# A change to a kernel

A Trainium2 kernel in Tile. Each change is traced through the code before it is run; then its result is given, and at the end why.

## The kernel

This version passes the check below. Parts that the changes do not touch are left out, as marked.

~~~python
import math
from contextlib import ExitStack, nullcontext
import concourse.bass as bass
import concourse.tile as tile
from concourse import mybir
from concourse._compat import with_exitstack
from concourse.masks import make_identity
F32 = mybir.dt.float32
BF16 = mybir.dt.bfloat16
I32 = mybir.dt.int32
AF = mybir.ActivationFunctionType
ALU = mybir.AluOpType
AX = mybir.AxisListType
PSUM = bass.MemoryType.PSUM
P = 128
B = 2
S = 1024
T = B * S
D = 128
NT = T // P
NTB = S // P
CH = 512
# ... lines 23 to 30 left out
L2_DI, L2_DS, L2_DC = 256, 16, 4
# ... lines 32 to 37 left out
def mm(c, out, lhsT, rhs, start=True, stop=True):
    c.nc.tensor.matmul(out, lhsT, rhs, start=start, stop=stop)
# ... lines 40 to 44 left out
def tt(c, out, a, b, op):
    c.nc.vector.tensor_tensor(out, a, b, op)
# ... lines 47 to 54 left out
    c.ident = cp.tile([P, P], F32, tag="ident", name="ident")
# ... lines 56 to 107 left out
    c.cols = {}
    loaded = []
    for n, rows in enumerate((rows1, rows2)):
# ... lines 111 to 113 left out
        at = 0
# ... lines 115 to 126 left out
        for n, (rt, rows, total) in enumerate(loaded):
            pt = ps.tile([P, total], F32, tag="mm", name=f"rows_ps{n}")
# ... lines 129 to 136 left out
def layernorm(c, sb, ps, r, out, n, eps, g=None, b=None, tag="ln", tags=("ln_sq", "ln_fac"), ptag="mm"):
    nc = c.nc
    xc = ps.tile([P, n], F32, tag=ptag, name=f"{tag}_xc")
# ... lines 140 to 146 left out
    nc.scalar.activation(fac, fac, AF.Exp, scale=-0.5)
# ... lines 148 to 152 left out
def layernorm_all(c, x, out, eps, name):
    tc = c.tc
    with tc.tile_pool(name=f"{name}_sb", bufs=2) as sb, tc.tile_pool(name=f"{name}_ps", bufs=3, space=PSUM) as ps:
        for b in range(B):
            layernorm(c, sb, ps, x[:, b * S : (b + 1) * S], out[:, b * S : (b + 1) * S], S, eps, tag=f"{name}{b}")
def transpose_cols(c, ps, out, rows, name, tag="tr"):
    E = rows.shape[2]
    for q in range(NT // 4):
        pt = ps.tile([E, CH], F32, tag=tag, name=f"{name}_t{q}")
# ... lines 162 to 164 left out
def softmax_last(c, sb, x, name):
    nc = c.nc
    _, A, E = x.shape
# ... lines 168 to 175 left out
def first_max(c, sb, x, name):
    nc = c.nc
    _, A, E = x.shape
# ... lines 179 to 183 left out
    first = sb.tile([P, A], F32, tag=f"{name}_f", name=f"{name}_f")
# ... lines 185 to 192 left out
def top_two(c, sb, p, name):
    _, A, E = p.shape
    m1, oh1 = first_max(c, sb, p, f"{name}_1")
    rest = sb.tile([P, A, E], F32, tag=f"{name}_rest", name=f"{name}_rest")
    c.nc.vector.scalar_tensor_tensor(rest, oh1, -4.0, p, ALU.mult, ALU.add)
    m2, oh2 = first_max(c, sb, rest, f"{name}_2")
# ... lines 199 to 201 left out
    E, nf = w1.shape[0], F // P
    for e in range(E):
        w1t = sb.tile([P, F], F32, tag="w1", name=f"{name}_w1_{e}", bufs=4)
        nc.sync.dma_start(w1t, w1[e])
        w2t = sb.tile([P, nf, D], F32, tag="w2", name=f"{name}_w2_{e}", bufs=4)
# ... lines 207 to 220 left out
def split3(c, wk, x, out, name, bufs=2, rtag="split_r", p=P):
# ... lines 222 to 224 left out
    rest = wk.tile([p, n], F32, tag=rtag, name=f"{name}_r", bufs=bufs)
# ... lines 226 to 228 left out
def l0_mha(c, w, xT, xnT, r, again=False):
    nc, tc = c.nc, c.tc
    HG, HD, NP, NR = 4, 8, 3, 75
    NG = L0_NHEAD // HG
    HT = NTB // 2
    LEAD = 24
    scale = 1.0 / math.sqrt(D // L0_NHEAD)
    with ExitStack() as es:
        wp = es.enter_context(tc.tile_pool(name="mha_w", bufs=1))
        wk = es.enter_context(tc.tile_pool(name="mha_wk", bufs=2))
        dp = es.enter_context(tc.tile_pool(name="mha_d", bufs=1, space=bass.MemoryType.DRAM))
        ps = es.enter_context(tc.tile_pool(name="mha_ps", bufs=3, space=PSUM))
# ... lines 241 to 248 left out
            pt = ps.tile([P, CH], F32, tag="mm", name=f"pt{q}")
# ... lines 250 to 284 left out
            pt = ps.tile([P, 3, D], F32, tag="mm", name="pt_w")
# ... lines 286 to 295 left out
            xc = ps.tile([P, CH], F32, tag="mm", name=f"n0_xc{tag}")
# ... lines 297 to 302 left out
            var = ps.tile([P, CH], F32, tag="mm", name=f"n0_var{tag}")
# ... lines 304 to 312 left out
                pq = ps.tile([P, CH], F32, tag="mm", name=f"pq{b}_{o}_{a}")
# ... lines 314 to 320 left out
                x3 = wk.tile([P, NP, CH], BF16, tag="x3", name=f"x3{b}_{o}_{a}", bufs=4)
# ... lines 322 to 334 left out
            pv = ps.tile([P, 4, D], F32, tag="mm", name=f"pv{b}_{g}")
# ... lines 336 to 351 left out
            pt2 = ps.tile([P, NG, D], F32, tag="mm", name="pt_wo")
# ... lines 353 to 387 left out
            sc = ps.tile([P, S], F32, tag="mm", name=f"sc{m}")
# ... lines 389 to 399 left out
            pm = ps.tile([NP * HG, CH], BF16, tag="mm", name=f"pm{s}_{h}")
# ... lines 401 to 414 left out
        def finish(b, h, osb, step):
            tag = f"{b}_{h}"
            cs = slice(h * CH, (h + 1) * CH)
            sums = ps.tile([16, CH], F32, tag="mm", name=f"sums{tag}")
# ... lines 419 to 429 left out
                    rb = ps.tile([P, 2, CH], F32, tag="mm", name=f"rb{tag}_{g}")
# ... lines 431 to 434 left out
            def project():
                po = ps.tile([P, CH], F32, tag="mm", name=f"po{tag}")
                for g in range(NG):
                    mm(c, po, woT[:, g, :], osb[:, g, cs], g == 0, g == NG - 1)
                at = slice(b * S + h * CH, b * S + (h + 1) * CH)
                nc.vector.scalar_tensor_tensor(r[:, at], po, c.cols["m_ob"], xnT[:, at], ALU.add, ALU.add)
# ... lines 441 to 458 left out
        with tc.manual_schedule(engines={mybir.EngineType.PE}):
# ... lines 460 to 471 left out
            for m in range(LEAD + n_max):
# ... lines 473 to 475 left out
                if n >= 0:
# ... lines 477 to 480 left out
                    cs = slice(h * CH, (h + 1) * CH)
# ... lines 482 to 485 left out
                    st = ps.tile([P, 2 * CH], F32, tag="mm", name=f"st{n}")
# ... lines 487 to 542 left out
    c.slots = {}
    for name, cap in MOE_CAP.items():
        n = (MOE_E[name] * cap + P) // P
        c.slots[name] = {}
# ... lines 547 to 553 left out
def token_rows(c, sb, ps, xT, name):
    nc = c.nc
    rows = sb.tile([P, NT, D], F32, tag="rows", name=f"{name}_rows")
    for q in range(NT // 4):
        pt = ps.tile([P, CH], F32, tag="q", name=f"{name}_pr{q}")
# ... lines 559 to 563 left out
def places(c, sb, ps, ohs, cap, name, all_or_none):
    nc = c.nc
    K, E = len(ohs), ohs[0].shape[2]
    used = ohs[0]
    if K > 1:
        used = sb.tile([P, NT, E], F32, tag="used", name=f"{name}_used")
        tt(c, used, ohs[0], ohs[1], ALU.add)
    uf = used.rearrange("p t e -> p (t e)")
    pr = ps.tile([P, 2, CH // 2], F32, tag="q", name=f"{name}_rank")
    mm(c, pr[:, 0, : NT * E], c.not_before, uf)
    mm(c, pr[:, 1, : NT * E], c.ones, uf)
    less, tot = (pr[:, n, : NT * E].rearrange("p (t e) -> p e t", e=E) for n in range(2))
# ... lines 576 to 586 left out
    if all_or_none:
# ... lines 588 to 590 left out
    else:
        mask = sb.tile([P, E, NT], F32, tag="sums", name=f"{name}_mask")
        nc.vector.tensor_scalar(mask, incl, cap - 0.5, None, ALU.is_lt)
    nc.vector.scalar_tensor_tensor(incl, bcast_last(c.iota[:, :E], NT), float(cap), incl, ALU.mult, ALU.add)
    spare = sb.tile([P, 1], F32, tag="spare", name=f"{name}_spare")
    nc.vector.tensor_scalar(spare, c.row_of, float(E * cap), None, ALU.add)
    nc.vector.scalar_tensor_tensor(incl, incl, spare, mask, ALU.subtract, ALU.mult)
    nc.vector.tensor_scalar(incl, incl, spare, None, ALU.add)
    pos = sb.tile([P, K, NT], F32, tag="pos", name=f"{name}_pos")
    for k, oh in enumerate(ohs):
        pick = sb.tile([P, NT, E], F32, tag="pick", name=f"{name}_pick{k}")
        tt(c, pick, oh, incl.rearrange("p e t -> p t e"), ALU.mult)
        nc.vector.tensor_reduce(pos[:, k, :], pick, AX.X, ALU.add)
# ... lines 604 to 610 stand in the diff
    R = cap // P
    xs, ys = c.slots[name]["x"], c.slots[name]["y"]
    rows = token_rows(c, sb, ps, xT, name)
    pos, count, keep = places(c, sb, ps, ohs, cap, name, all_or_none)
    if all_or_none:
        for k, oh in enumerate(ohs):
            tt(c, oh, oh, bcast_mid(keep, NT), ALU.mult)
            kept = sb.tile([P, NT], F32, tag="kept", name=f"{name}_kept{k}")
            nc.vector.tensor_reduce(kept, oh, AX.X, ALU.add)
            tt(c, gates[k], gates[k], kept, ALU.mult)
    else:
        over = sb.tile([P, 1], F32, tag="over", name=f"{name}_over")
        nc.vector.tensor_reduce(over, count, AX.X, ALU.max)
        n = int(name[1])
        nc.vector.tensor_scalar(c.bad[:, n : n + 1], over, cap + 0.5, None, ALU.is_gt)
    yield
    for t in range(NT):
        for k in range(K):
# ... lines 629 to 655 stand in the diff
            for f in range(nf):
# ... lines 657 to 681 stand in the diff
    combT = sb.tile([E, T], F32, tag="combT", name=f"{name}_combT")
    b2t = sb.tile([E, D], F32, tag="b2", name=f"{name}_b2d")
    nc.sync.dma_start(b2t, b2)
    for oh, g in zip(ohs, gates):
        tt(c, oh, oh, bcast_last(g, E), ALU.mult)
    if len(ohs) > 1:
        tt(c, ohs[0], ohs[0], ohs[1], ALU.add)
    if keep is not None:
        tt(c, ohs[0], ohs[0], bcast_mid(keep, NT), ALU.mult)
    transpose_cols(c, ps, combT, ohs[0], name, tag="q")
    with tc.tile_pool(name=f"{name}_acc", bufs=1, space=PSUM) as pa, tc.tile_pool(name=f"{name}_pd", bufs=1, space=PSUM) as pd:
        acc = [pa.tile([P, CH], F32, tag=f"acc{ch}", name=f"{name}_acc{ch}") for ch in range(NCH)]
        for ch in range(NCH):
            mm(c, acc[ch], b2t, combT[:, ch * CH : (ch + 1) * CH], True, False)
        experts(c, sb, pd, acc, xT, w1, w2, b1, combT, F, func, name, out_chunk)
def l0_attn(c, w, xnT, xT):
    nc, tc = c.nc, c.tc
    with tc.tile_pool(name="a0_w", bufs=2) as wp, tc.tile_pool(name="a0", bufs=2) as sb, tc.tile_pool(
        name="a0_y", bufs=1
    ) as yp, tc.tile_pool(name="a0_ps", bufs=3, space=PSUM) as ps:
        y = [xnT[:, b * S : (b + 1) * S] for b in range(B)]
        NF = L0_F // P
        for l in range(L0_LAYERS):
# ... lines 705 to 711 left out
            def col(key, l=l):
                return c.cols[key][:, l : l + 1]
            def elu1(pq, bias, out, ksum, tag):
                e = sb.tile([P, S], F32, tag="e", name=f"a0_e{tag}")
                nc.scalar.activation(e, pq, AF.Exp, bias=bias)
# ... lines 717 to 719 left out
            Q, woc, ob = [None] * B, [None] * B, [None] * B
            lns = [None] * B
            for b in range(B):
                tag = f"{l}_{b}"
                pk = ps.tile([P, S], F32, tag="mm", name=f"a0_pk{tag}")
                mm_wide(c, pk, wqkvo[:, 1, :], y[b])
                K = sb.tile([P, S], F32, tag="K", name=f"a0_K{tag}")
                ksum = sb.tile([P, 1], F32, tag="ksum", name=f"a0_ksum{tag}")
                elu1(pk, col("bk"), K, ksum, f"k{tag}")
                pv = ps.tile([P, S], F32, tag="mm", name=f"a0_pv{tag}")
# ... lines 730 to 732 left out
                pq = ps.tile([P, S], F32, tag="mm", name=f"a0_pq{tag}")
# ... lines 734 to 744 left out
                pb = ps.tile([P, 1], F32, tag="mm", name=f"a0_pb{tag}")
# ... lines 746 to 748 left out
            yield
            for b in range(B):
                nc.scalar.activation(Q[b], Q[b], AF.Ln, scale=lns[b], bias=c.tiny)
            r = [None] * B
            for b in range(B):
                nc.scalar.activation(Q[b], Q[b], AF.Tanh, scale=0.5)
                pa = ps.tile([P, S], F32, tag="mm", name=f"a0_pa{l}_{b}")
                mm_wide(c, pa, woc[b], Q[b])
                r[b] = sb.tile([P, S], F32, tag="r", name=f"a0_r{l}_{b}")
                nc.scalar.activation(r[b], pa, AF.Gelu_apprx_tanh, bias=ob[b])
                tt(c, r[b], r[b], y[b], ALU.add)
            yield
            x1 = [None] * B
            for b in range(B):
                x1[b] = sb.tile([P, S], F32, tag="x1", name=f"a0_x1{l}_{b}")
                layernorm(c, sb, ps, r[b], x1[b], S, 1e-6, col("ln1_s"), col("ln1_b"), tag=f"a0_n1{l}_{b}")
            for b in range(B):
                yield
                h = sb.tile([P, NF, S], F32, tag="h", name=f"a0_h{l}_{b}")
                for f in range(NF):
                    ph = ps.tile([P, S], F32, tag="mm", name=f"a0_ph{l}_{b}_{f}")
                    mm_wide(c, ph, wf1[:, f * P : (f + 1) * P], x1[b])
                    nc.scalar.activation(
                        h[:, f, :], ph, AF.Gelu_apprx_tanh, bias=c.cols["bf1"][:, 4 * l + f : 4 * l + f + 1]
                    )
                pf = ps.tile([P, S], F32, tag="mm", name=f"a0_pf{l}_{b}")
                for f in range(NF):
                    mm_wide(c, pf, wf2[:, f, :], h[:, f, :], f == 0, f == NF - 1)
                r[b] = sb.tile([P, S], F32, tag="r", name=f"a0_r2{l}_{b}")
                nc.scalar.activation(r[b], pf, AF.Gelu_apprx_tanh, bias=col("bf2"))
                tt(c, r[b], r[b], x1[b], ALU.add)
            for b in range(B):
                y[b] = yp.tile([P, S], F32, tag=f"y{b}", name=f"a0_y{l}_{b}")
                layernorm(c, sb, ps, r[b], y[b], S, 1e-6, col("ln2_s"), col("ln2_b"), tag=f"a0_n2{l}_{b}")
# ... lines 783 to 791 stand in the diff
def l0_experts(c, w, sb, ps, x, x1, r, general):
    nc, cols = c.nc, c.cols
    for ch in range(NCH):
        cs = slice(ch * CH, (ch + 1) * CH)
        layernorm(c, sb, ps, r[:, cs], x1[:, cs], CH, 1e-5, cols["m_ln1_g"], cols["m_ln1_b"], tag=f"n0a{ch}", ptag="q")
        yield
    ohs, gates = l0_route(c, w, sb, ps, x1)
    yield
    def out_chunk(ch, acc):
        cs = slice(ch * CH, (ch + 1) * CH)
        tt(c, r[:, cs], x1[:, cs], acc, ALU.add)
    args = (w["L0_ffn_w1"], w["L0_ffn_w2"], cols["l0_b1"], w["L0_ffn_b2"], L0_EF, AF.Relu)
    if general:
        dense_moe(c, sb, "m0", x1, ohs, gates, None, *args, ps, out_chunk)
    else:
        yield from moe_sparse(c, sb, ps, "m0", x1, ohs, gates, *args, out_chunk)
    for ch in range(NCH):
        cs = slice(ch * CH, (ch + 1) * CH)
        layernorm(c, sb, ps, r[:, cs], x1[:, cs], CH, 1e-5, cols["m_ln2_g"], cols["m_ln2_b"], tag=f"n0b{ch}", ptag="q")
        tt(c, x[:, cs], x[:, cs], x1[:, cs], ALU.add)
        yield
def layer0(c, w, xT, xnT, general=False):
    tc = c.tc
    with tc.tile_pool(name="l0", bufs=1) as sb:
        r = sb.tile([P, T], F32, tag="r0", name="l0_r")
        l0_mha(c, w, xT, xnT, r, general)
        with tc.tile_pool(name="e0", bufs=1) as s2, tc.tile_pool(name="e0_ps", bufs=2, space=PSUM) as ps:
            x1 = s2.tile([P, T], F32, tag="x1", name="l0_x1")
            moe = l0_experts(c, w, s2, ps, xT, x1, r, general)
            if general:
                for _ in moe:
                    pass
            else:
                in_turn(l0_attn(c, w, xnT, xT), moe)
        if general:
            for _ in l0_attn(c, w, xnT, xT):
                pass
def l1_gsa_scan(c, w, xnT, oT):
    nc, tc = c.nc, c.tc
    HP = L1_H // 2
    with ExitStack() as es:
        wp = es.enter_context(tc.tile_pool(name="g_w", bufs=1))
        sb = es.enter_context(tc.tile_pool(name="g_sb", bufs=1))
        wk = es.enter_context(tc.tile_pool(name="g_wk", bufs=2))
        ps = es.enter_context(tc.tile_pool(name="g_ps", bufs=2, space=PSUM))
        pa = es.enter_context(tc.tile_pool(name="g_pa", bufs=1, space=PSUM))
# ... lines 838 to 857 left out
        for b in range(B):
# ... lines 859 to 879 left out
            po = pa.tile([P, S], F32, tag="po", name=f"l1_po{b}")
            for hp in range(HP):
# ... lines 882 to 887 left out
                for k in range(L1_K):
# ... lines 889 to 895 left out
                    pr = wk.tile([P, S], F32, tag="pr", name=f"l1_pr{tag}")
# ... lines 897 to 910 left out
                for v in range(L1_K):
# ... lines 912 to 917 left out
                    pr = wk.tile([P, S], F32, tag="pr", name=f"l1_pr2{tag}")
# ... lines 919 to 938 left out
def l1_gsa(c, w, xnT, oT):
# ... lines 940 to 942 left out
    with ExitStack() as es:
        wp = es.enter_context(tc.tile_pool(name="g_w", bufs=1))
        sb = es.enter_context(tc.tile_pool(name="g_sb", bufs=1))
        wk = es.enter_context(tc.tile_pool(name="g_wk", bufs=2))
# ... lines 947 to 961 left out
        first = wp.tile([P, S], F32, tag="first", name="first")
# ... lines 963 to 977 left out
        for n in range(4):
            qds.append(wp.tile([P, L1_H, P], F32, tag=f"qd{n}", name=f"l1_qd{n}"))
            nc.gpsimd.memset(qds[n], 0.0)
        with tc.tile_pool(name="g_ps0", bufs=3, space=PSUM) as ps:
            for b in range(B):
# ... lines 983 to 986 left out
                    pq = ps.tile([P, S], F32, tag="mm", name=f"l1_pq{b}_{n}")
# ... lines 988 to 991 left out
                for g in range(2):
                    gs = slice(4 * g, 4 * g + 4)
                    pk = ps.tile([P, 4, 2, D], F32, tag="mm", name=f"l1_pk{b}_{g}")
# ... lines 995 to 997 left out
                    nc.scalar.activation(kt[b][:, gs, :], pk[:, :, 0, :], AF.Silu)
                    nc.vector.tensor_copy(vt[b][:, gs, :], pk[:, :, 1, :])
                yield
            for b in range(B):
                xb = xnT[:, b * S : (b + 1) * S]
                ef.append(sb.tile([P, 2, S], F32, tag=f"ef{b}", name=f"l1_ef{b}"))
                sf.append(sb.tile([P, 2, S], F32, tag=f"sf{b}", name=f"l1_sf{b}"))
                for a in range(2):
                    pz = ps.tile([P, S], F32, tag="mm", name=f"l1_pz{b}_{a}")
                    mm_wide(c, pz, wf[:, a * P : (a + 1) * P], xb)
                    at = 2 * b + a
                    g = wk.tile([P, S], F32, tag="g", name=f"l1_g{b}_{a}")
                    nc.scalar.activation(g, pz, AF.Abs)
                    nc.scalar.activation(g, g, AF.Exp, scale=-1.0)
                    nc.scalar.activation(g, g, AF.Ln, bias=1.0)
                    nc.vector.scalar_tensor_tensor(g, pz, 0.0, g, ALU.min, ALU.subtract)
                    nc.scalar.activation(g, g, AF.Exp, scale=0.125)
                    s = wk.tile([P, S], F32, tag="s", name=f"l1_s{b}_{a}")
                    nc.vector.tensor_scalar(s, g, -1.0, 1.0, ALU.mult, ALU.add)
                    nc.vector.tensor_copy(first[:, 0:S:P], g[:, 0:S:P])
                    nc.vector.memset(g[:, 0:S:P], 0.0)
                    e = ef[b][:, a, :]
                    nc.vector.tensor_tensor_scan(e, g, first, 0.0, ALU.mult, ALU.add)
                    nc.vector.tensor_scalar(
                        stat[:, at * NTB : (at + 1) * NTB], e[:, P - 1 : S : P], 1e-14, None, ALU.is_ge
# ... lines 1023 to 1026 left out
                    yield
            ok = wp.tile([P, 1], F32, tag="ok", name="l1_okp")
            nc.vector.tensor_reduce(ok, stat, AX.X, ALU.min)
            nc.vector.tensor_scalar(c.bad[:, 1:2], ok, 0.5, None, ALU.is_lt)
        with tc.tile_pool(name="g_ps", bufs=1, space=PSUM) as ps:
            hk, hv = [None] * B, [None] * B
            for n in range(NTB):
                for b in range(B):
                    tag = f"{b}_{n}"
                    ts = slice(n * P, (n + 1) * P)
# ... lines 1037 to 1043 stand in the diff
                    tt(c, at, pa, bcast_mid(upto, L1_H), ALU.mult)
                    pr = ps.tile([P, 2, 2 * P], F32, tag="pr", name=f"l1_pr{tag}")
                    for a in range(2):
                        nc.tensor.transpose(pr[:, 0, a * P : (a + 1) * P], sf[b][:, a, ts], c.ident)
                    for a in range(2):
                        nc.tensor.transpose(pr[:, 1, a * P : (a + 1) * P], ef[b][:, a, ts], c.ident)
                    se = wk.tile([P, 2, 2 * P], F32, tag="se", name=f"l1_se{tag}")
                    nc.scalar.copy(se, pr)
# ... lines 1052 to 1054 left out
                    if n:
                        mm(c, lg.rearrange("p h m -> p (h m)"), q[b][:, ts], hk[b], True, False)
                    for h in range(L1_H):
                        mm(c, lg[:, h], at[:, h], ss[:, h * L1_M : (h + 1) * L1_M], n == 0, n == 0 or h == L1_H - 1)
# ... lines 1059 to 1063 left out
                    nc.scalar.activation(p, p, AF.Exp)
# ... lines 1065 to 1069 left out
                    pp = ps.tile([P, 2, P], F32, tag="pr", name=f"l1_pp{tag}")
                    for a in range(2):
                        nc.tensor.transpose(pp[:, a, :], pf[:, a * P : (a + 1) * P], c.ident)
                    pt = wk.tile([P, 2, P], F32, tag="pt", name=f"l1_pt{tag}")
                    nc.scalar.copy(pt, pp)
                    pw = ps.tile([P, 2, 2, 2 * P], F32, tag="pw", name=f"l1_pw{tag}")
                    for h in range(L1_H):
                        a, r = divmod(h, 2)
                        rows = slice(HF * r, HF * r + HF)
                        mm(c, pw[:, r, a, 0:P], sf[b][rows, a, ts], pt[rows, a, :])
# ... lines 1080 to 1082 left out
                    po = ps.tile([P, P], F32, tag="pu", name=f"l1_po{tag}")
# ... lines 1084 to 1086 left out
                    for h in range(L1_H):
                        hs = slice(32 * h, 32 * h + 32)
# ... lines 1089 to 1111 left out
                    end = (n + 1) * P - 1
# ... lines 1113 to 1118 left out
        with tc.tile_pool(name="g_ps1", bufs=2, space=PSUM) as ps:
            for b in range(B):
                ob = oT[:, b * S : (b + 1) * S]
                sq = wk.tile([P, S], F32, tag="s", name=f"l1_sq{b}")
                nc.scalar.activation(sq, ob, AF.Square)
                ms = ps.tile([P, S], F32, tag="mm", name=f"l1_ms{b}")
                mm_wide(c, ms, hmean.rearrange("p h v -> p (h v)"), sq)
                nc.scalar.activation(sq, ms, AF.Ln, bias=c.eps[1e-5])
                nc.scalar.activation(sq, sq, AF.Exp, scale=-0.5)
                nc.vector.scalar_tensor_tensor(ob, ob, c.cols["gnorm"], sq, ALU.mult, ALU.mult)
def transposed_weight(c, sb, ps, src, name, n=1, tag="tw"):
    nc = c.nc
    rows = src.shape[0]
    nat = sb.tile([rows, P], F32, tag=f"{name}_n", name=f"{name}_n")
    nc.sync.dma_start(nat, src)
    pt = ps.tile([P, rows], F32, tag=tag, name=f"{name}_p")
    nc.tensor.transpose(pt, nat, c.ident[:rows, :rows])
    out = sb.tile([P, rows], F32, tag=f"{name}_t", name=f"{name}_t")
    nc.vector.tensor_copy(out, pt)
    return out
def l1_route(c, w, sb, ps, xT):
    nc = c.nc
    E = L1_E
# ... lines 1142 to 1146 left out
    m1, oh1, m2, oh2 = top_two(c, sb, p, "r1")
    return [oh1, oh2], [m1, m2]
def l1_experts(c, w, sb, ps, x, xn, general):
    ohs, gates = l1_route(c, w, sb, ps, xn)
    yield
    def out_chunk(ch, acc):
        cs = slice(ch * CH, (ch + 1) * CH)
        tt(c, x[:, cs], x[:, cs], acc, ALU.add)
    args = (w["L1_ffn_W1"], w["L1_ffn_W2"], c.cols["l1_b1"], w["L1_ffn_b2"], L1_EF, AF.Relu)
    if general:
# ... lines 1157 to 1163 stand in the diff
    with tc.tile_pool(name="l1", bufs=1) as sb:
        oT = sb.tile([P, T], F32, tag="oT", name="l1_oT")
        wo = sb.tile([P, D], F32, tag="wo", name="l1_wo")
        nc.sync.dma_start(wo, w["L1_attn_Wo"])
        with tc.tile_pool(name="e1", bufs=1) as s2, tc.tile_pool(name="e1_ps", bufs=2, space=PSUM) as ps:
            moe = l1_experts(c, w, s2, ps, xT, xnT, general)
            if general:
# ... lines 1171 to 1177 stand in the diff
            for ch in range(NCH):
                cs = slice(ch * CH, (ch + 1) * CH)
                po = ps.tile([P, CH], F32, tag="po", name=f"l1_pr{ch}")
                mm(c, po, wo, oT[:, cs])
                tt(c, xT[:, cs], xT[:, cs], po, ALU.add)
def l2_mamba(c, w, xnT, xT):
    nc, tc = c.nc, c.tc
    NH = L2_DI // P
    NR = 2 * L2_DS + 1
# ... lines 1187 to 1198 stand in the diff
        w_x = wp.tile([P, NH, NR], F32, tag="w_x", name="w_x")
        nc.sync.dma_start(w_x, w["L2_attn_W_x"].rearrange("(a p) n -> p a n", p=P))
        w_dt = wp.tile([1, L2_DI], F32, tag="w_dt", name="w_dt")
        nc.sync.dma_start(w_dt, w["L2_attn_W_dt"])
        am = wp.tile([P, NH, L2_DS], F32, tag="am", name="am")
        nc.sync.dma_start(am, w["L2_attn_A_log"].rearrange("(a p) s -> p a s", p=P))
        w_out = wp.tile([P, NH, D], F32, tag="w_out", name="w_out")
        nc.sync.dma_start(w_out, w["L2_attn_W_out"].rearrange("(a p) d -> p a d", p=P))
        NK = 64 + L2_DS
        sel3 = wp.tile([NK, L2_DS, P], BF16, tag="sel3", name="sel3")
        nc.gpsimd.memset(sel3, 0.0)
        for l in range(3):
            rows = slice(32 * l, 32 * l + L2_DS)
            nc.vector.tensor_copy(sel3[rows], bcast_last(c.ident[rows, rows], P))
        cst = []
        for b in range(B):
            t = wp.tile([NK, S], BF16, tag=f"cst{b}", name=f"cst{b}")
# ... lines 1216 to 1225 stand in the diff
        xc, zs, dt, dx, bd = {}, {}, {}, {}, []
        for b in range(B):
            xb = xnT[:, b * S : (b + 1) * S]
            for a in range(NH):
                px = ps.tile([P, S], F32, tag="mm", name=f"px{b}_{a}")
                mm_wide(c, px, w_in[:, a * P : (a + 1) * P], xb)
                nc.scalar.copy(pre[a][:, PAD:], px)
                t = xc[b, a] = sb.tile([P, S], F32, tag=f"xc{b}{a}", name=f"xc{b}_{a}")
                bias = c.cols["conv_b"][:, a : a + 1]
                if b == 0:
                    nc.vector.tensor_scalar(t, pre[a][:, 0:S], cw[:, a, 0:1], None, ALU.mult)
                    for j in range(1, L2_DC):
                        nc.vector.scalar_tensor_tensor(t, pre[a][:, j : j + S], cw[:, a, j : j + 1], t, ALU.mult, ALU.add)
                    nc.scalar.activation(t, t, AF.Silu, bias=bias)
                else:
                    pv = ps.tile([P, S], F32, tag="mm", name=f"pcv{b}_{a}")
                    for o in range(0, S, CH):
                        for j in range(L2_DC):
                            mm(c, pv[:, o : o + CH], diag[:, a, j, :], pre[a][:, o + j : o + j + CH], j == 0, j == PAD)
                    nc.scalar.activation(t, pv, AF.Silu, bias=bias)
            for a in range(NH):
                pz = ps.tile([P, S], F32, tag="mm", name=f"pz{b}_{a}")
                mm_wide(c, pz, w_in[:, L2_DI + a * P : L2_DI + (a + 1) * P], xb)
                zs[b, a] = sb.tile([P, S], F32, tag=f"zs{b}{a}", name=f"zs{b}_{a}")
                nc.scalar.activation(zs[b, a], pz, AF.Silu)
            if b == 0:
                nc.scalar.activation(am, am, AF.Exp)
                nc.vector.tensor_scalar(am, am, -1.0, None, ALU.mult)
            pr = ps.tile([NR, S], F32, tag="mm", name=f"pdbc{b}")
            for k in range(2):
                cs = slice(k * CH, (k + 1) * CH)
                for a in range(NH):
                    mm(c, pr[:, cs], w_x[:, a, :], xc[b, a][:, cs], a == 0, a == NH - 1)
            rows = wk.tile([NR, S], F32, tag="rowsd", name=f"rows{b}", bufs=1)
            nc.scalar.copy(rows, pr)
            d = dp.tile([L2_DS, S], F32, tag=f"bd{b}", name=f"bd{b}")
# ... lines 1262 to 1268 stand in the diff
            yield
            eng = nc.gpsimd if b else nc.vector
            for a in range(NH):
                bias = c.cols["b_dt"][:, a : a + 1]
                pd = ps.tile([P, S], F32, tag="mm", name=f"pd{b}_{a}")
                mm_wide(c, pd, w_dt[:, a * P : (a + 1) * P], rows[0:1, :])
                t = dt[b, a] = sb.tile([P, S], F32, tag=f"dt{b}{a}", name=f"dt{b}_{a}")
                nc.vector.tensor_scalar(t, pd, bias, 0.0, ALU.add, ALU.max)
                e = dx[b, a] = sb.tile([P, S], F32, tag=f"dx{b}{a}", name=f"dx{b}_{a}")
                nc.scalar.activation(e, pd, AF.Abs, bias=bias)
                nc.scalar.activation(e, e, AF.Exp, scale=-1.0)
                w1 = wk.tile([P, S], F32, tag="h", name=f"w1{b}_{a}")
                nc.vector.tensor_scalar(w1, e, 1.0, None, ALU.add)
                nc.vector.scalar_tensor_tensor(e, w1, 1.0, e, ALU.subtract, ALU.subtract)
                nc.scalar.activation(w1, w1, AF.Ln)
                eng.tensor_tensor(w1, w1, e, ALU.subtract)
                eng.tensor_tensor(t, t, w1, ALU.add)
# ... lines 1286 to 1339 stand in the diff
    wr = transposed_weight(c, sb, ps, w["L2_ffn_gate_w"], "r2_w", tag="q")
    lg = router_logits(c, ps, xT, wr, E, "r2")
    p = sb.tile([P, NT, E], F32, tag="p", name="r2_p")
    nc.vector.tensor_copy(p, lg)
    softmax_last(c, sb, p, "r2_s")
    m1, oh1, m2, oh2 = top_two(c, sb, p, "r2")
    s = sb.tile([P, NT], F32, tag="s", name="r2_sum")
    tt(c, s, m1, m2, ALU.add)
    nc.vector.tensor_scalar(s, s, 1e-10, None, ALU.max)
    nc.vector.reciprocal(s, s)
    tt(c, m1, m1, s, ALU.mult)
    tt(c, m2, m2, s, ALU.mult)
    return [oh1, oh2], [m1, m2]
def l2_experts(c, w, sb, ps, x, xn, general):
    nc = c.nc
    ohs, gates = l2_route(c, w, sb, ps, xn)
    yield
    def out_chunk(ch, acc):
        cs = slice(ch * CH, (ch + 1) * CH)
        t = sb.tile([P, CH], F32, tag="clip", name=f"m2_clip{ch}")
        tt(c, t, xn[:, cs], acc, ALU.add)
        nc.vector.tensor_scalar(t, t, -100.0, 100.0, ALU.max, ALU.min)
        tt(c, x[:, cs], x[:, cs], t, ALU.add)
    args = (w["L2_ffn_w1"], w["L2_ffn_w2"], c.cols["l2_b1"], w["L2_ffn_b2"], L2_EF, AF.Gelu)
# ... lines 1364 to 1370 stand in the diff
    with tc.tile_pool(name="e2", bufs=1) as s2, tc.tile_pool(name="e2_ps", bufs=2, space=PSUM) as ps:
        moe = l2_experts(c, w, s2, ps, xT, xnT, general)
        if general:
# ... lines 1374 to 1380 stand in the diff
def l3_attn(c, w, xnT, oT):
    nc, tc = c.nc, c.tc
    scale = D ** -0.5
    with ExitStack() as es:
        wp = es.enter_context(tc.tile_pool(name="t_w", bufs=1))
        sb = es.enter_context(tc.tile_pool(name="t_sb", bufs=1))
        wk = es.enter_context(tc.tile_pool(name="t_wk", bufs=2))
        wT = {}
        with tc.tile_pool(name="t_ps0", bufs=2, space=PSUM) as ps0:
# ... lines 1390 to 1398 left out
        ps = es.enter_context(tc.tile_pool(name="t_ps", bufs=2, space=PSUM))
        pt = es.enter_context(tc.tile_pool(name="t_pt", bufs=1, space=PSUM))
        po = es.enter_context(tc.tile_pool(name="t_po", bufs=2, space=PSUM))
        for b in range(B):
            xb = xnT[:, b * S : (b + 1) * S]
            qT = sb.tile([P, S], F32, tag="qT", name=f"t_q{b}")
            kT = sb.tile([P, S], F32, tag="kT", name=f"t_k{b}")
            for key, dst, bias in (("Wq", qT, "l3_bq"), ("Wk", kT, "l3_bk")):
                pq = ps.tile([P, S], F32, tag="mm", name=f"t_p{key}{b}")
                mm_wide(c, pq, wT[key], xb)
                nc.vector.tensor_scalar(dst, pq, c.cols[bias], None, ALU.add)
            v = sb.tile([P, NTB, D], F32, tag="v", name=f"t_v{b}")
            pv = ps.tile([P, NTB, D], F32, tag="mm", name=f"t_pv{b}")
# ... lines 1412 to 1415 left out
            for t in range(NTB):
                n = (t + 1) * P
                sc = ps.tile([P, S], F32, tag="mm", name=f"t_sc{b}_{t}")
# ... lines 1419 to 1428 left out
                su = wk.tile([P, 1], F32, tag="su", name=f"t_su{b}_{t}")
# ... lines 1430 to 1467 left out
def layer3(c, w, xT, xnT, out):
    nc, tc = c.nc, c.tc
    layernorm_all(c, xT, xnT, 1e-5, "n3")
    I = L3_I
    NI = (I + P - 1) // P
    TG = 4
    with tc.tile_pool(name="l3", bufs=1) as sb:
        oT = sb.tile([P, T], F32, tag="oT", name="l3_oT")
# ... lines 1476 to 1481 left out
        with tc.tile_pool(name="f_ps0", bufs=2, space=PSUM) as ps:
            woT = transposed_weight(c, sb, ps, w["L3_attn_Wo"], "l3_wo")
            with tc.tile_pool(name="f_q0", bufs=1) as qp:
# ... lines 1485 to 1506 left out
            with tc.tile_pool(name="f_q1", bufs=1) as qp:
# ... lines 1508 to 1522 left out
        with tc.tile_pool(name="f", bufs=2) as fp, tc.tile_pool(name="f_ps", bufs=2, space=PSUM) as ps:
            for q in range(NT // TG):
# ... lines 1525 to 1536 left out
                for j in range(TG):
                    t = q * TG + j
                    ts = slice(t * P, (t + 1) * P)
# ... lines 1540 to 1557 left out
def four_layers(ctx: ExitStack, tc: tile.TileContext, w: dict, out: bass.AP):
    c = Ctx()
    c.nc, c.tc = tc.nc, tc
    xp = ctx.enter_context(tc.tile_pool(name="x", bufs=1))
    c.const = ctx.enter_context(tc.tile_pool(name="const", bufs=1))
    xT = xp.tile([P, T], F32, tag="xT", name="xT")
    xnT = xp.tile([P, T], F32, tag="xnT", name="xnT")
    c.dram = ctx.enter_context(tc.tile_pool(name="slots", bufs=1, space=bass.MemoryType.DRAM))
    for general in (False, True):
        if general:
            with tc.tile_pool(name="flag", bufs=1) as sb, tc.tile_pool(name="flag_ps", bufs=1, space=PSUM) as ps:
                worst = sb.tile([P, 1], F32, tag="worst", name="worst")
                c.nc.vector.tensor_reduce(worst, c.bad, AX.X, ALU.max)
                pc = ps.tile([1, 1], F32, tag="pc", name="bad_pc")
# ... lines 1572 to 1581 left out
def kernel(**inputs):
# ... lines 1583 to 1588 left out
    arrays, args = {}, {}
# ... lines 1590 to 1592 left out
        args[name] = nc.dram_tensor(f"in_{name}_dram", a.shape, _mybir.dt.from_np(a.dtype), kind="ExternalInput").ap()
    outs = []
    for i, (shape, dtype) in enumerate(_OUTS):
        dt = _mybir.dt.from_np(_np.dtype(dtype))
        outs.append(nc.dram_tensor(f"out_{i}_dram", shape, dt, kind="ExternalOutput").ap())
# ... lines 1598 to 1601 left out
~~~

## The check

Each version is built for the chip and then run in the instruction-level simulator with its race detector on. The run must end, and the outputs must be finite and agree with the reference within bounds. A version can fail by a data race, a semaphore race, a deadlock, NaN or inf, wrong values, a read of memory that it has not written, or a refusal by the build. The simulator fills memory that was never written with NaN and refuses most reads of bytes that still belong to an earlier tile. Tile gives a tile its slot at its first write; tiles of one tag take their slots in the order in which the code first writes them, while other ready work may be reordered; a deadlock over slots is found when the kernel is built.

## Change 1, to the kernel above

~~~diff
--- before.py
+++ after.py
@@ -604,7 +604,7 @@
     rows = sb.tile([P, K, NT], I32, tag="posi", name=f"{name}_posi")
     nc.vector.tensor_copy(rows, pos)
     return rows, count, keep
-def moe_sparse(c, sb, ps, name, xT, ohs, gates, w1, w2, b1, b2, F, func, out_chunk, all_or_none=False):
+def moe_sparse(c, sb, ps, name, xT, ohs, gates, w1, w2, b1, b2, F, func, out_chunk, all_or_none=False, group=4, fine=False):
     nc = c.nc
     E, K, nf = w1.shape[0], len(ohs), F // P
     cap = MOE_CAP[name]
@@ -629,27 +629,37 @@
             nc.gpsimd.indirect_dma_start(
                 xs[:, :], bass.IndirectOffsetOnAxis(ap=pos[:, k, t : t + 1], axis=0), rows[:, t, :], None
             )
-    yield
+        if t % 4 == 3:
+            yield
     b2t = sb.tile([E, D], F32, tag="b2", name=f"{name}_b2")
     nc.sync.dma_start(b2t, b2)
-    for e in range(E):
+    def load(e):
         w1t = sb.tile([P, F], F32, tag="w1", name=f"{name}_w1_{e}", bufs=3)
         nc.sync.dma_start(w1t, w1[e])
         w2t = sb.tile([P, nf, D], F32, tag="w2", name=f"{name}_w2_{e}", bufs=3)
         nc.sync.dma_start(w2t, w2[e].rearrange("(f p) d -> p f d", p=P))
         xe = sb.tile([P, R, D], F32, tag="xe", name=f"{name}_xe{e}", bufs=3)
-        part = slice(e * cap, (e + 1) * cap)
-        nc.sync.dma_start(xe, xs[part, :].rearrange("(p r) d -> p r d", p=P))
+        nc.sync.dma_start(xe, xs[e * cap : (e + 1) * cap, :].rearrange("(p r) d -> p r d", p=P))
+        return w1t, w2t, xe
+    loaded = [load(0), load(1)]
+    for e in range(E):
+        w1t, w2t, xe = loaded[e]
+        if e + 2 < E:
+            loaded.append(load(e + 2))
         pt = ps.tile([P, cap], F32, tag="q", name=f"{name}_pt{e}")
         for r in range(R):
             nc.tensor.transpose(pt[:, r * P : (r + 1) * P], xe[:, r, :], c.ident)
         xeT = sb.tile([P, cap], F32, tag="xeT", name=f"{name}_xeT{e}", bufs=2)
         nc.scalar.copy(xeT, pt)
+        if fine:
+            yield
         h = sb.tile([P, nf, cap], F32, tag="h", name=f"{name}_h{e}", bufs=2)
         for f in range(nf):
             ph = ps.tile([P, cap], F32, tag="q", name=f"{name}_ph{e}_{f}")
             mm(c, ph, w1t[:, f * P : (f + 1) * P], xeT)
             nc.scalar.activation(h[:, f, :], ph, func, bias=b1[:, e * nf + f : e * nf + f + 1])
+        if fine:
+            yield
         py = ps.tile([P, R, D], F32, tag="q", name=f"{name}_py{e}")
         for r in range(R):
             mm(c, py[:, r, :], c.sel[:E, e, :], b2t, True, False)
@@ -657,25 +667,35 @@
                 mm(c, py[:, r, :], h[:, f, r * P : (r + 1) * P], w2t[:, f, :], False, f == nf - 1)
         ye = sb.tile([P, R, D], F32, tag="ye", name=f"{name}_ye{e}", bufs=2)
         nc.scalar.copy(ye, py)
-        nc.sync.dma_start(ys[part, :].rearrange("(p r) d -> p r d", p=P), ye)
+        nc.sync.dma_start(ys[e * cap : (e + 1) * cap, :].rearrange("(p r) d -> p r d", p=P), ye)
         yield
-    for t in range(NT):
-        for k in range(K):
-            g = sb.tile([P, D], F32, tag="yg", name=f"{name}_yg{t}_{k}", bufs=6)
-            nc.gpsimd.indirect_dma_start(
-                g, None, ys[:, :], bass.IndirectOffsetOnAxis(ap=pos[:, k, t : t + 1], axis=0)
-            )
-            gate = gates[k][:, t : t + 1]
-            if k == 0:
-                nc.vector.tensor_scalar(rows[:, t, :], g, gate, None, ALU.mult)
-            else:
-                nc.vector.scalar_tensor_tensor(rows[:, t, :], g, gate, rows[:, t, :], ALU.mult, ALU.add)
-        if t % 4 == 3:
-            yield
-            pt = ps.tile([P, CH], F32, tag="q", name=f"{name}_back{t}")
-            for j in range(4):
-                nc.tensor.transpose(pt[:, j * P : (j + 1) * P], rows[:, t - 3 + j, :], c.ident)
-            out_chunk(t // 4, pt)
+    got = []
+    def fetch(t0):
+        for t in range(t0, min(NT, t0 + group)):
+            gs = []
+            for k in range(K):
+                g = sb.tile([P, D], F32, tag="yg", name=f"{name}_yg{t}_{k}", bufs=2 * group * K)
+                nc.gpsimd.indirect_dma_start(
+                    g, None, ys[:, :], bass.IndirectOffsetOnAxis(ap=pos[:, k, t : t + 1], axis=0)
+                )
+                gs.append(g)
+            got.append(gs)
+    fetch(0)
+    for t0 in range(0, NT, group):
+        yield
+        fetch(t0 + group)
+        for t in range(t0, t0 + group):
+            for k in range(K):
+                gate = gates[k][:, t : t + 1]
+                if k == 0:
+                    nc.vector.tensor_scalar(rows[:, t, :], got[t][k], gate, None, ALU.mult)
+                else:
+                    nc.vector.scalar_tensor_tensor(rows[:, t, :], got[t][k], gate, rows[:, t, :], ALU.mult, ALU.add)
+            if t % 4 == 3:
+                pt = ps.tile([P, CH], F32, tag="q", name=f"{name}_back{t}")
+                for j in range(4):
+                    nc.tensor.transpose(pt[:, j * P : (j + 1) * P], rows[:, t - 3 + j, :], c.ident)
+                out_chunk(t // 4, pt)
 def dense_moe(c, sb, name, xT, ohs, gates, keep, w1, w2, b1, b2, F, func, ps, out_chunk):
     nc, tc = c.nc, c.tc
     E = w1.shape[0]
@@ -783,9 +803,11 @@
         for b in range(B):
             xb = xT[:, b * S : (b + 1) * S]
             tt(c, xb, xb, y[b], ALU.add)
-def in_turn(first, second, every=1):
+def in_turn(first, second, lead=0, pause=(0, 0)):
+    for _ in range(lead):
+        next(second, None)
     for n, _ in enumerate(first):
-        if n % every == 0:
+        if not 0 <= n - pause[0] < pause[1]:
             next(second, None)
     for _ in second:
         pass
@@ -1037,7 +1059,7 @@
                     qd = qds[(2 * n + b) % 4]
                     for h in range(L1_H):
                         rows = slice(32 * h, 32 * h + 32)
-                        nc.gpsimd.tensor_copy(qd[rows, h, :], q[b][rows, ts])
+                        nc.scalar.copy(qd[rows, h, :], q[b][rows, ts])
                     pa = ps.tile([P, L1_H, P], F32, tag="pa", name=f"l1_pa{tag}")
                     mm(c, pa.rearrange("p h t -> p (h t)"), k[b][:, ts], qd.rearrange("p h t -> p (h t)"))
                     at = wk.tile([P, L1_H, P], F32, tag="at", name=f"l1_at{tag}")
@@ -1157,7 +1179,7 @@
         keep = places(c, sb, ps, ohs, MOE_CAP["m1"], "m1", True)[2]
         dense_moe(c, sb, "m1", xn, ohs, gates, keep, *args, ps, out_chunk)
     else:
-        yield from moe_sparse(c, sb, ps, "m1", xn, ohs, gates, *args, out_chunk, all_or_none=True)
+        yield from moe_sparse(c, sb, ps, "m1", xn, ohs, gates, *args, out_chunk, all_or_none=True, group=2)
 def layer1(c, w, xT, xnT, general=False):
     nc, tc = c.nc, c.tc
     layernorm_all(c, xT, xnT, 1e-5, "n1")
@@ -1171,7 +1193,7 @@
                 for _ in moe:
                     pass
             else:
-                in_turn(l1_gsa(c, w, xnT, oT), moe)
+                in_turn(l1_gsa(c, w, xnT, oT), moe, lead=1, pause=(14, 1))
         if general:
             l1_gsa_scan(c, w, xnT, oT)
         with tc.tile_pool(name="o1_ps", bufs=4, space=PSUM) as ps:
@@ -1187,12 +1209,12 @@
     with ExitStack() as es:
         wp = es.enter_context(tc.tile_pool(name="s_w", bufs=1))
         sb = es.enter_context(tc.tile_pool(name="s_sb", bufs=1))
-        wk = es.enter_context(tc.tile_pool(name="s_wk", bufs=2))
-        bp = es.enter_context(tc.tile_pool(name="s_bp", bufs=4))
         dp = es.enter_context(tc.tile_pool(name="s_d", bufs=1, space=bass.MemoryType.DRAM))
         prep = es.enter_context(ExitStack())
+        pw = prep.enter_context(tc.tile_pool(name="s_pw", bufs=1))
+        wk = prep.enter_context(tc.tile_pool(name="s_pk", bufs=2))
         ps = prep.enter_context(tc.tile_pool(name="s_ps", bufs=3, space=PSUM))
-        w_in = wp.tile([P, 2 * L2_DI], F32, tag="w_in", name="w_in")
+        w_in = pw.tile([P, 2 * L2_DI], F32, tag="w_in", name="w_in")
         nc.sync.dma_start(w_in, w["L2_attn_W_in"])
         cw = wp.tile([P, NH, L2_DC], F32, tag="cw", name="cw")
         nc.sync.dma_start(cw, w["L2_attn_conv_w"].rearrange("(a p) o k -> p a (o k)", p=P))
@@ -1216,10 +1238,10 @@
             nc.gpsimd.memset(t, 0.0)
             cst.append(t)
         PAD = L2_DC - 1
-        pre = [wp.tile([P, PAD + S], F32, tag=f"pre{a}", name=f"pre{a}") for a in range(NH)]
+        pre = [pw.tile([P, PAD + S], F32, tag=f"pre{a}", name=f"pre{a}") for a in range(NH)]
         for a in range(NH):
             nc.vector.memset(pre[a][:, 0:PAD], 0.0)
-        diag = bp.tile([P, NH, L2_DC, P], F32, tag="bb", name="diag")
+        diag = wk.tile([P, NH, L2_DC, P], F32, tag="diag", name="diag", bufs=1)
         for a in range(NH):
             for j in range(L2_DC):
                 nc.vector.tensor_scalar(diag[:, a, j, :], c.ident, cw[:, a, j : j + 1], None, ALU.mult)
@@ -1262,7 +1284,7 @@
             nc.sync.dma_start(d, rows[1 : 1 + L2_DS, :])
             bd.append(d)
             for o in range(0, S, CH):
-                x3 = bp.tile([NR, 3, CH], BF16, tag="bb", name=f"s_x3{b}_{o}")
+                x3 = wk.tile([NR, 3, CH], BF16, tag="x3", name=f"s_x3{b}_{o}")
                 split3(c, wk, rows[:, o : o + CH], x3, f"s_sp{b}_{o}", rtag="u", p=NR)
                 for l in range(3):
                     nc.sync.dma_start(cst[b][32 * l : 32 * l + L2_DS, o : o + CH], x3[1 + L2_DS :, l, :])
@@ -1286,54 +1308,92 @@
                 eng.tensor_tensor(e, t, xc[b, a], ALU.mult)
             yield
         prep.close()
-        pa = es.enter_context(tc.tile_pool(name="s_pa", bufs=1, space=PSUM))
-        late = [None]
-        def mult(h, py, b, s, tag, o):
-            pc = pa.tile([P, CH], F32, tag="pc", name=f"pc{tag}_{o}")
-            mm(c, pc, sel3[:, s, :], cst[b][:, o : o + CH])
-            pr = wk.tile([P, CH], F32, tag="prh", name=f"spr{tag}_{o}", bufs=3)
-            tt(c, pr, h[:, o : o + CH], pc, ALU.mult)
-            mm(c, py[:, o : o + CH], c.ident, pr, s == 0, s == L2_DS - 1)
-        def end(b, a, py):
-            y = dx[b, a]
-            nc.vector.scalar_tensor_tensor(y, xc[b, a], c.cols["D"][:, a : a + 1], py, ALU.mult, ALU.add)
-            eng = nc.gpsimd if b == 0 or a == 0 else nc.vector
-            eng.tensor_tensor(y, y, zs[b, a], ALU.mult)
-            if a < NH - 1:
-                return
-            for o in range(0, S, CH):
-                po = pa.tile([P, CH], F32, tag="pc", name=f"s_po{b}_{o}")
-                for k in range(NH):
-                    mm(c, po, w_out[:, k, :], dx[b, k][:, o : o + CH], k == 0, k == NH - 1)
-                xo = xT[:, b * S + o : b * S + o + CH]
-                tt(c, xo, xo, po, ALU.add)
+        pa = es.enter_context(tc.tile_pool(name="s_pa", bufs=2, space=PSUM))
+        wk = es.enter_context(tc.tile_pool(name="s_wk", bufs=3))
+        bp = es.enter_context(tc.tile_pool(name="s_bp", bufs=18))
+        N = 2 * B * NH * L2_DS
+        carry = {}
         for b in range(B):
             for a in range(NH):
-                py = pa.tile([P, S], F32, tag="py", name=f"py{b}_{a}")
-                for s in range(L2_DS):
-                    tag = f"{b}_{a}_{s}"
-                    bb = bp.tile([P, S], F32, tag="bb", name=f"bb{tag}")
-                    nc.sync.dma_start(bb, bd[b][s].partition_broadcast(P))
-                    u = wk.tile([P, S], F32, tag="u", name=f"su{tag}")
-                    nc.gpsimd.tensor_tensor(u, dx[b, a], bb, ALU.mult)
-                    h = wk.tile([P, S], F32, tag="h", name=f"sh{tag}")
-                    for o in (0, CH):
-                        da = pa.tile([P, CH], F32, tag="da", name=f"da{tag}_{o}", bufs=3)
-                        nc.scalar.activation(da, dt[b, a][:, o : o + CH], AF.Exp, scale=am[:, a, s : s + 1])
-                        nc.vector.tensor_tensor_scan(
-                            h[:, o : o + CH], da, u[:, o : o + CH], h[:, o - 1 : o] if o else 0.0, ALU.mult, ALU.add
-                        )
-                        if o == 0 and late[0]:
-                            late[0]()
-                            late[0] = None
-                    mult(h, py, b, s, tag, 0)
-                    def rest(h=h, py=py, b=b, a=a, s=s, tag=tag):
-                        mult(h, py, b, s, tag, CH)
-                        if s == L2_DS - 1:
-                            end(b, a, py)
-                    late[0] = rest
+                carry[b, a] = wp.tile([P, L2_DS], F32, tag=f"carry{b}{a}", name=f"carry{b}{a}")
+        bb, us, das, hs, pcs, pys = {}, {}, {}, {}, {}, {}
+        def at(k):
+            r, s = divmod(k, L2_DS)
+            r, a = divmod(r, NH)
+            b, o = divmod(r, 2)
+            return b, o, a, s
+        def load(k):
+            if k < N:
+                b, o, a, s = at(k)
+                if a == 0:
+                    t = bb[2 * b + o, s] = bp.tile([P, CH], F32, tag="bb", name=f"bb{k}")
+                    nc.sync.dma_start(t, bd[b][s, o * CH : (o + 1) * CH].partition_broadcast(P))
+        def inputs(k):
+            if k < N:
+                b, o, a, s = at(k)
+                us[k] = wk.tile([P, CH], F32, tag="su", name=f"su{k}")
+                nc.gpsimd.tensor_tensor(us[k], dx[b, a][:, o * CH : (o + 1) * CH], bb[2 * b + o, s], ALU.mult)
+        def decays(k):
+            if k < N:
+                b, o, a, s = at(k)
+                das[k] = pa.tile([P, CH], F32, tag="da", name=f"da{k}", bufs=3)
+                nc.scalar.activation(das[k], dt[b, a][:, o * CH : (o + 1) * CH], AF.Exp, scale=am[:, a, s : s + 1])
+        def scan(k):
+            b, o, a, s = at(k)
+            hs[k] = wk.tile([P, CH], F32, tag="sh", name=f"sh{k}")
+            nc.vector.tensor_tensor_scan(
+                hs[k], das[k], us[k], carry[b, a][:, s : s + 1] if o else 0.0, ALU.mult, ALU.add
+            )
+        def rows_c(k):
+            if k < N:
+                b, o, a, s = at(k)
+                pcs[k] = pa.tile([P, CH], F32, tag="pc", name=f"pc{k}")
+                mm(c, pcs[k], sel3[:, s, :], cst[b][:, o * CH : (o + 1) * CH])
+        def end(b, o, a, py):
+            cs = slice(o * CH, (o + 1) * CH)
+            y = dx[b, a][:, cs]
+            nc.vector.scalar_tensor_tensor(y, xc[b, a][:, cs], c.cols["D"][:, a : a + 1], py, ALU.mult, ALU.add)
+            nc.gpsimd.tensor_tensor(y, y, zs[b, a][:, cs], ALU.mult)
+        def project(b, o):
+            po = pa.tile([P, CH], F32, tag="pc", name=f"s_po{b}_{o}")
+            for a in range(NH):
+                mm(c, po, w_out[:, a, :], dx[b, a][:, o * CH : (o + 1) * CH], a == 0, a == NH - 1)
+            xo = xT[:, b * S + o * CH : b * S + (o + 1) * CH]
+            tt(c, xo, xo, po, ALU.add)
+        with tc.manual_schedule():
+            for k in range(19):
+                load(k)
+            inputs(0)
+            inputs(1)
+            decays(0)
+            decays(1)
+            rows_c(0)
+            for k in range(N + 1):
+                load(k + 19)
+                inputs(k + 2)
+                decays(k + 2)
+                if k < N:
+                    scan(k)
+                if k == 0:
+                    rows_c(1)
+                    continue
+                b, o, a, s = at(k - 1)
+                if o == 0:
+                    nc.scalar.copy(carry[b, a][:, s : s + 1], hs[k - 1][:, CH - 1 : CH])
+                pr = wk.tile([P, CH], F32, tag="prh", name=f"spr{k - 1}")
+                tt(c, pr, hs[k - 1], pcs[k - 1], ALU.mult)
+                if s == 4 and a == 0 and b + o:
+                    project(*divmod(2 * b + o - 1, 2))
+                rows_c(k + 1)
+                if s == 0:
+                    pys[b, o, a] = pa.tile([P, CH], F32, tag="py", name=f"py{b}_{o}_{a}", bufs=1)
+                py = pys[b, o, a]
+                mm(c, py, c.ident, pr, s == 0, s == L2_DS - 1)
+                if s == L2_DS - 1:
+                    end(b, o, a, py)
+                if k % 2 == 1:
                     yield
-        late[0]()
+            project(1, 1)
 def l2_route(c, w, sb, ps, xT):
     nc = c.nc
     E = L2_E
@@ -1364,7 +1424,7 @@
     if general:
         dense_moe(c, sb, "m2", xn, ohs, gates, None, *args, ps, out_chunk)
     else:
-        yield from moe_sparse(c, sb, ps, "m2", xn, ohs, gates, *args, out_chunk)
+        yield from moe_sparse(c, sb, ps, "m2", xn, ohs, gates, *args, out_chunk, group=1, fine=True)
 def layer2(c, w, xT, xnT, general=False):
     tc = c.tc
     layernorm_all(c, xT, xnT, 1e-5, "n2")
@@ -1374,7 +1434,7 @@
             for _ in moe:
                 pass
         else:
-            in_turn(l2_mamba(c, w, xnT, xT), moe)
+            in_turn(l2_mamba(c, w, xnT, xT), moe, lead=2)
     if general:
         for _ in l2_mamba(c, w, xnT, xT):
             pass
~~~

### Trace

1. Hunks in order.
   - `moe_sparse` signature: `group=4, fine=False`.
   - Scatter loop: yields every four `t` instead of once at the end.
   - Expert loads: moved into `load(e)`, two experts ahead, tags w1/w2/xe with `bufs=3`. Two `fine` yields are added.
   - Gather: split into `fetch` and use; tag yg goes from 6 to `2 * group * K` buffers.
   - `in_turn`: `lead` and `pause` replace `every`.
   - `l1_gsa`: the qd copy moves from GpSimd to ScalarE.
   - Layers 1 and 2: new arguments.
   - `l2_mamba` prep: w_in, pre, diag, x3 and the old wk move into pools that `prep.close()` ends.
   - `l2_mamba` main: rewritten by half-sequence (`CH`=512), with tags bb 18, su/sh/prh 3, da 3, pc 2, py 1, carry tiles, all under `tc.manual_schedule()`.

2. Expert loads: does `load(e + 2)` need a slot that is still wanted? Before the loop, experts 0 and 1 hold two slots. At e=0 expert 2 takes the third. At e=1 expert 3 needs expert 0's slot, whose last readers are the transposes of `xe`, the `ph` matmuls and the `py` matmuls of trip 0, all written earlier. At e=E-2 the guard `if e + 2 < E` stops loading. The `xs` reads stand after the whole scatter loop in the code, so the tracked write-then-read order is kept. This place closes.

3. Gather: `fetch(0)` stands after the last `ys` store in code order. With m1, group=2, K=2, yg has 8 slots: `fetch(0)` takes 4, `fetch(2)` takes 4, and `fetch(4)` comes after t=0 and t=1 were consumed in trip t0=0. The last trip t0=14 calls `fetch(16)`, whose range is empty. With m2, group=1, 4 slots: two live, two incoming. NT=16 is divisible by 4, 2 and 1, so `got[t]` always exists. `if t % 4 == 3` reads `rows[:, t - 3 + j, :]`, all written earlier in the code. The destination `rows` overwrites scatter sources, but those DMA reads come earlier and are tracked.

4. `in_turn`: with the defaults, `0 <= n < 0` is never true, so each trip advances the second generator; the printed callers do not use `every`. With `lead=2`, route and the part before the scatter loop run ahead; `next(second, None)` tolerates an early end. The tail `for _ in second` finishes the rest. No q tile (e2_ps, 2 slots) stays live across a yield: `pt` is copied to xeT before the `fine` yield, and each `ph` is activated before the next yield. No hold-and-wait arises.

5. qd copy on ScalarE: `qd[rows, h, :]` and `q[b][rows, ts]` are SBUF at partition starts 32h, the same rows the GpSimd copy used. The GpSimd memset of qd and the PE reader are tracked across engines.

6. PSUM. Prep: mm of S fp32 is 2 banks x 3 = 6, plus q's 2, is 8. Main: da 3 + pc 2 + py 1 = 6, plus 2, is 8. The Trainium skill gives eight banks of 2 KiB, and each CH tile is exactly 512 x 4 = 2048 bytes. It fits with none spare, and two live tiles never share a bank.

7. SBUF. Old main: u and h 2x4 KiB each, prh 6, bb 16, rowsd 4, w_in 2, pre about 8, near 52 KiB. New main: bb 18x2=36, su/sh/prh 18, carry small, near 54 KiB; m2's yg shrinks from 6 to 4 slots, giving 1 KiB back. Prep is smaller than main. In layer 0 yg grows by 1 or 5 KiB depending on a K whose line is left out; the total cannot be formed.

8. bb: 18 slots under forced order; can `load(k+19)` need a tile whose reader comes later? Tiles are loaded only for a=0, numbered 16g+s at position 32g+s, and last read by `inputs(32g+16+s)`. First reuse: tile 18 (g=1, s=2, position 34) is loaded at k=15 and takes tile 0's slot, last read by `inputs(16)`, issued at k=14. One trip to spare. Tiles 16 and 17 use the two unused slots, since the initial 19 calls load only 16. Generally, the load at k=32g+s-19 follows the reader at k=32g+s-20. For s=0 and s=1 the old tile belongs to two groups earlier. No cycle.

9. su and da: `inputs(k+2)` replaces tile k-1, consumed by `scan(k-1)` one trip before. sh: `scan(k)` takes the slot of k-3. py with one slot: the new py at s=0 follows `end` of the previous trip, which reads the old one on VectorE.

10. pc with two slots: at trip k, pc[k-1] and pc[k] are live; `pr` reads pc[k-1], then `rows_c(k+1)`. At s==4 a `po` slips in: it takes pc[k-1]'s slot, is read by the `xo` add, and `rows_c(k+1)` then needs a slot while pc[k] is still live. Slots come from a free pool at first write, so po's freed slot serves; po's reader is written before it. No cycle.

11. Values. `at(k)` orders b, o, a, s; N=128. For o=0, carry column s is copied from `hs[k-1][:, CH-1]` on trip k; its reader at o=1 is position 32 later. Every column is written before it is read. `end(b,o,a)` overwrites only columns `cs` of dx, after all sixteen `inputs` of that (b,o,a); o=1 uses other columns. `project(*divmod(2*b+o-1,2))` at a=0, s=4 picks the preceding (b,o), whose two `end` calls are done. Trip k=128 has no scan, handles position 127, and `project(1,1)` follows. The py accumulation starts at s==0 and stops at 15 in its own bank.

12. Operands: GpSimd multiplies use dx, bb, zs, all SBUF; the PSUM py goes to VectorE with one PSUM input, which the Trainium skill permits. The scan has da in PSUM and su in SBUF. ACT writes fp32 to da. `wk` is rebound after prep; the inner functions look it up when called, so they see the new pool. The prep pools close last-in first-out, and their bytes are reused under tracked releases.

13. Yields inside `manual_schedule` put the moe instructions into the same forced order on every engine. Could a queue block for ever? Each wait found in steps 2 to 11 points to an instruction written earlier, so program order itself is a valid schedule. SP's bb loads and w1 loads wait only on earlier instructions.

14. Forecast: a pass. The riskiest new access is the reuse of bb slots under forced order, closed by `inputs(k + 2)` standing one trip before the matching `load(k + 19)`. What remains open is layer 0's space and the builder's handling of a manual block shared by two generators.

Verdict before the run: it passes the check (chance of passing: 77 in 100).

### Result

The version passed the check.

## Why change 1 passed

A near version deadlocked:

~~~text
DeadlockException: Deadlock detected!
Tile su41_9293 (needed by I-9294, InstTensorTensor from kernel.py::1335) is waiting for a slot of tag 'su' of pool 's_wk' (bufs=3); all of that tag's slots are held by su38_9243, su39_9254, su40_9282.
Tile s_po0_0_9265 (needed by I-9266, InstMatmult from kernel.py::39) is waiting for a slot of tag 'pc' of pool 's_pa' (bufs=2); all of that tag's slots are held by pc37_9249, pc38_9260.
If the tiles on a line above must be live at the same time, raise bufs= for their tag or give some of them another tag.
  line 1656, in kernel: with _tile.TileContext(nc) as tc:
~~~

From that version to this one:

~~~diff
--- before.py
+++ after.py
@@ -1375,19 +1375,21 @@
                 if k < N:
                     scan(k)
+                if k == 0:
+                    rows_c(1)
+                    continue
+                b, o, a, s = at(k - 1)
+                if o == 0:
+                    nc.scalar.copy(carry[b, a][:, s : s + 1], hs[k - 1][:, CH - 1 : CH])
+                pr = wk.tile([P, CH], F32, tag="prh", name=f"spr{k - 1}")
+                tt(c, pr, hs[k - 1], pcs[k - 1], ALU.mult)
+                if s == 4 and a == 0 and b + o:
+                    project(*divmod(2 * b + o - 1, 2))
                 rows_c(k + 1)
-                if k:
-                    b, o, a, s = at(k - 1)
-                    if o == 0:
-                        nc.scalar.copy(carry[b, a][:, s : s + 1], hs[k - 1][:, CH - 1 : CH])
-                    if s == 0:
-                        pys[b, o, a] = pa.tile([P, CH], F32, tag="py", name=f"py{b}_{o}_{a}", bufs=1)
-                    py = pys[b, o, a]
-                    pr = wk.tile([P, CH], F32, tag="prh", name=f"spr{k - 1}")
-                    tt(c, pr, hs[k - 1], pcs[k - 1], ALU.mult)
-                    mm(c, py, c.ident, pr, s == 0, s == L2_DS - 1)
-                    if s == L2_DS - 1:
-                        end(b, o, a, py)
-                    if s == 4 and a == 0 and b + o:
-                        project(*divmod(2 * b + o - 1, 2))
+                if s == 0:
+                    pys[b, o, a] = pa.tile([P, CH], F32, tag="py", name=f"py{b}_{o}_{a}", bufs=1)
+                py = pys[b, o, a]
+                mm(c, py, c.ident, pr, s == 0, s == L2_DS - 1)
+                if s == L2_DS - 1:
+                    end(b, o, a, py)
                 if k % 2 == 1:
                     yield
~~~

The place that could most easily have broken is the `pc` tag, which has two slots shared by the `rows_c` tiles and the projection's `s_po`. `project` runs in trip k=37, where `at(36)` gives s=4, a=0, b+o=1.

In the near version `rows_c(k + 1)` stood ahead of `project` in that trip. pc37 and pc38 were therefore placed ahead of `s_po0_0`, and the message lists exactly those two as the holders. pc37 is freed by the `tt` that makes `spr37`, a VectorE instruction of trip 38. The forced order puts it behind `tt(c, xo, xo, po, ALU.add)`, also VectorE, which needs `s_po0_0`. The cycle is closed: po waits for pc37's reader, which waits for po. The `su` line is likely a consequence: `scan(38)` stands behind the same add, so su38 to su40 stay held and su41 waits.

This version runs `tt(c, pr, hs[k - 1], pcs[k - 1], ALU.mult)` first, then `project`, then `rows_c(k + 1)`. Of the `pc` tiles written before po, only pc36 and pc37 can still hold slots, and pc36's reader is already written. pc38 then waits for a slot freed by po's add, written just before it. The rule comes from the statement of Tile under "The check" (first writes in code order) and from the message.

The trace in hindsight. Step 10 decided it: two live tiles, po in pc[k-1]'s slot, and "po's reader is written before it". Step 14 ranked `bb` reuse as riskiest; its one trip of margin recounts correctly (`inputs(16)` at k=14, `load(34)` at k=15), but the near run broke at `pc`, which step 10 had closed. Step 10 did not spell out that VectorE order makes the opposite placement a cycle. Step 13's claim about the other generator's instructions under the manual block rested on a guess. The pass settles, for this build and simulator run, both doubts left open: layer 0's space, where K is not printed, and the shared manual block. Nothing was run on a chip.

To carry over. When a forced schedule lets two kinds of tile share a tag, list the first writes in code order at the trip where the extra tile appears. Check that the reader freeing each needed slot stands before, on its engine, any instruction that waits for the new tile.
